# A change to a kernel

A Trainium2 kernel in raw Bass. Each change is traced through the code before it is run; then its result is given, and at the end why.

## The inputs

From the reference program:

~~~python
kernel_name = 'mk_adaln_d1_jaxref_r8_17d791'
~~~

The reference program's inputs, by name, type and shape:

~~~text
L0_attn_hidden: float32 [8, 256, 256]
L0_attn_W_pack: float32 [256, 4096]
L0_attn_W_o: float32 [2048, 256]
L0_attn_conv_k: float32 [8, 2]
L0_attn_conv_v: float32 [8, 2]
L0_ffn_w_norm: float32 [256]
L0_ffn_w_router: float32 [256, 32]
L0_ffn_w_gate: float32 [32, 256, 176]
L0_ffn_w_up: float32 [32, 256, 176]
L0_ffn_w_down: float32 [32, 176, 256]
L0_ffn_sw_gate: float32 [256, 704]
L0_ffn_sw_up: float32 [256, 704]
L0_ffn_sw_down: float32 [704, 256]
L0_ffn_w_shared_gate: float32 [256, 1]
L0_c: float32 [8, 256]
L0_wmod: float32 [256, 1536]
~~~

## The kernel

This version passes the check below. Parts that the changes do not touch are left out, as marked.

~~~python
from contextlib import ExitStack
import concourse.bass as bass
from concourse import mybir
F32 = mybir.dt.float32
F32R = mybir.dt.float32r
I32 = mybir.dt.int32
ALU = mybir.AluOpType
ACT = mybir.ActivationFunctionType
AXX = mybir.AxisListType.X
PN = 128
B, S, H = 8, 256, 256
HC = H // PN
NH, NKV, HD = 16, 8, 128
E, TOPK, F, CAP = 32, 4, 176, 128
FH = F // 2
FS = 704
FT = -(-FS // PN)
FB = (FT - 1) * PN
FR = FS - FB
NPAIR = B // 2
LAST = NPAIR - 1
TOK = 2 * S
TT = TOK // PN
GROUPS = NKV
UNITS = 4 * GROUPS
NU = UNITS * NPAIR
# ... lines 27 to 40 left out
SWC = 2 * FS // SW_PARTS
NSUM = 3
# ... lines 43 to 45 left out
def adaln_block(nc, x, w_pack, w_o, conv_k, conv_v, w_norm, w_router, w_gate, w_up, w_down, sw_gate, sw_up,
                sw_down, w_sgate, c_in, wmod, cos_t, sin_t, mask_t, ident_t, tri_t, ebase_t, out):
    ctx = ExitStack()
    with ctx:
        def sb(name, shape, dt=F32, where=ctx):
            return where.enter_context(nc.sbuf_tensor(name, shape, dt))
        def sem(name):
            return ctx.enter_context(nc.semaphore(name))
        mod_d = nc.dram_tensor("mod_rows", [B, 4 * H], F32, kind="Internal").ap()
        slots_d = nc.dram_tensor("slot_rows", [E * CAP, ROW], F32, kind="Internal").ap()
        acc_d = [nc.dram_tensor(f"expert_sum{i}", [B * S + PN, H], F32, kind="Internal").ap() for i in range(NSUM)]
        base_d = nc.dram_tensor("residual_rows", [B * S, H], F32, kind="Internal").ap()
        xnt_d = nc.dram_tensor("xn_transposed", [NPAIR, PN, 2, HC, TOK], F32, kind="Internal").ap()
# ... lines 59 to 68 left out
        modT = sb("modT", [PN, 4, B])
        scT = sb("scT", [PN, HC, B])
# ... lines 71 to 75 left out
        token_no = sb("token_no", [PN, NPAIR * TT], I32)
        token = sb("token", [PN, NPAIR, TT])
        slot_id = sb("slot_id", [PN, E])
        sgate = sb("sgate", [PN, NPAIR, TT])
        carry = sb("carry", [PN, TT + 1, E])
        att = ExitStack()
        hT_hi = sb("hT_hi", [PN, 2, HC, TOK], F32R, att)
        hT_lo = sb("hT_lo", [PN, 2, HC, TOK], F32R, att)
        hst = sb("hst", [PN, HC, TOK], F32, att)
        qsw = sb("qsw", [PN, NQSW, TOK], F32, att)
        qr = sb("qr", [PN, 2, 2, TOK], F32, att)
        kr = sb("kr", [PN, TOK], F32, att)
        k0 = sb("k0", [PN, 2, S + 1], F32, att)
        v0 = sb("v0", [PN, 2, S + 1], F32, att)
        kc = sb("kc", [PN, 2, TOK], F32, att)
        vT = sb("vT", [PN, TOK], F32, att)
        vN = sb("vN", [PN, 2, TOK], F32, att)
        rows8 = ExitStack()
        c_sb = sb("c_sb", [B, H], F32, rows8)
        sc = sb("sc", [B, H], F32, rows8)
        rows8.close()
# ... lines 97 to 109 left out
        mods = ExitStack()
        wm = sb("wm", [PN, HC, 6 * H], F32, mods)
        mod = sb("mod", [B, 4 * H], F32, mods)
        gabs = sb("gabs", [B, H], F32, mods)
        gsgn = sb("gsgn", [B, H], F32, mods)
        mods.close()
        xnT_hi = sb("xnT_hi", [PN, HC, TOK], F32R, att)
        xnT_lo = sb("xnT_lo", [PN, HC, TOK], F32R, att)
# ... lines 118 to 135 left out
        proj_w = ExitStack()
        w_hi, w_lo, wraw = {}, {}, {}
        for j in W_ORDER:
            w_hi[j] = sb(f"w_hi{j}", [PN, HC, WC], F32R, proj_w)
            raws = ExitStack()
            wraw[j] = sb(f"wraw{j}", [PN, HC, WC], F32, raws)
            raws.close()
            w_lo[j] = sb(f"w_lo{j}", [PN, HC, WC], F32R, proj_w)
        proj_w.close()
        exps = ExitStack()
        sw_hi = sb("sw_hi", [PN, HC, 2 * FS], F32R, exps)
        sw_stack = ExitStack()
        swraw = sb("swraw", [PN, HC, 2 * FS], F32, sw_stack)
        sw_stack.close()
        sw_lo = sb("sw_lo", [PN, HC, 2 * FS], F32R, exps)
        rings = ExitStack()
        wgu = sb("wgu", [PN, RING, 2, HC, F], F32, rings)
        wd = sb("wd", [FH, RING, 2, H], F32, rings)
        rings.close()
        late_sums = sb("late_sums", [PN, NPAIR - 1, NSUM, TT, H], F32, exps)
        exps.close()
# ... lines 157 to 166 stand in the diff
        hh = sb("hh", [PN, 2, F])
        hhT = sb("hhT", [FH, 2, 2 * PN])
# ... lines 169 to 177 stand in the diff
            return ctx.enter_context(nc.psum_tensor(name, [PN, 512], F32))
        PJ = [bank("PJ0"), bank("PJ1")]
        U = [bank("U0"), bank("U1"), bank("U2")]
        OUT = [bank("OUT0"), bank("OUT1")]
        XB = bank("XB")
        SC = (U[0], U[1])
        PT = (U[2], OUT[0])
        YE = (OUT[1], XB)
        DN = (OUT[1], U[2])
        def xnt_bank(p, b):
            return OUT[0] if (p, b) == (LAST, 1) else XB
        GU = ((PJ[0], PJ[1]), (U[0], U[1]))
        GU_FLUSH = (U[2], XB)
        def gu_banks(q, f):
            return GU_FLUSH if (q, f) == (0, 1) else GU[f % 2]
        ld_c, ld_ident, ld_wm, ld_xin, ld_xres, ld_bcm = sem("ld_c"), sem("ld_ident"), sem("ld_wm"), sem("ld_xin"), sem("ld_xres"), sem("ld_bcm")
        ld_wmr, ld_const, ld_wr, ld_wo = sem("ld_wmr"), sem("ld_const"), sem("ld_wr"), sem("ld_wo")
        ld_w = [sem(f"ld_w{j}") for j in range(8)]
        st_mod, st_zero, st_base, st_xnt, st_scat = sem("st_mod"), sem("st_zero"), sem("st_base"), sem("st_xnt"), sem("st_scat")
        silu_done, sct_ps, sct_done, mod_ps, rows_done, mod_done, modt_ps, modt_done = (
            sem(n) for n in ("silu_done", "sct_ps", "sct_done", "mod_ps", "rows_done", "mod_done", "modt_ps", "modt_done"))
        w_hi_done, w_lo_done, wr_hi_done, wr_lo_done, fills = (
            sem(n) for n in ("w_hi_done", "w_lo_done", "wr_hi_done", "wr_lo_done", "fills"))
        dve_own, act_own, pool_own = sem("dve_own"), sem("act_own"), sem("pool_own")
        var1, rstd1_done, xhat_done, ht_ps, ht_used, h_hi_done, h_lo_done = (
            sem(n) for n in ("var1", "rstd1_done", "xhat_done", "ht_ps", "ht_used", "h_hi_done", "h_lo_done"))
        pj_ps, pj_act, pj_dve, t2_done, rope_done, k0_done, kc_done, vt_ps, vn_done = (
            sem(n) for n in ("pj_ps", "pj_act", "pj_dve", "t2_done", "rope_done", "k0_done", "kc_done", "vt_ps", "vn_done"))
        sc_ps, sneg_done, exp_done, rinv_done, norm_done, pt_ps, pt_done, pv_ps, ot_done = (
            sem(n) for n in ("sc_ps", "sneg_done", "exp_done", "rinv_done", "norm_done", "pt_ps", "pt_done", "pv_ps", "ot_done"))
        y_ps, yg_done, x1_done, var2, rstd2_done, h2_done, rms_done, xn_done, base_done = (
            sem(n) for n in ("y_ps", "yg_done", "x1_done", "var2", "rstd2_done", "h2_done", "rms_done", "xn_done", "base_done"))
        xnt_ps, xnt_hi_done, xnt_lo_done, lg_ps, z_done, ex_done, chosen_done, pos_ps, pos_used, route_done, probs_done, carried = (
            sem(n) for n in ("xnt_ps", "xnt_hi_done", "xnt_lo_done", "lg_ps", "z_done", "ex_done", "chosen_done", "pos_ps", "pos_used", "route_done", "probs_done", "carried"))
        ld_gu = [sem(f"ld_gu{i}") for i in range(HALF)]
        ld_wd = [sem(f"ld_wd{i}") for i in range(HALF)]
        ld_xe = [sem(f"ld_xe{i}") for i in range(HALF)]
        xe_ps, xe_done, told, gu_ps, sgl_done, hh_done, hh_ps, hht_done, ye_ps, ye_done = (
            sem(n) for n in ("xe_ps", "xe_done", "told", "gu_ps", "sgl_done", "hh_done", "hh_ps", "hht_done", "ye_ps", "ye_done"))
        ld_sw, ld_swd, ld_gb = sem("ld_sw"), sem("ld_swd"), sem("ld_gb")
        ld_xs = [sem("ld_xs0"), sem("ld_xs1")]
        ld_bas = [sem(f"ld_bas{q}") for q in range(NPAIR)]
        ld_sums = [sem(f"ld_sums{q}") for q in range(NPAIR)]
        st_acc = [sem(f"st_acc{i}") for i in range(NSUM)]
        st_accz = sem("st_accz")
        gated, based = sem("gated"), sem("based")
        st_out = [sem("st_out0"), sem("st_out1")]
# ... lines 225 to 230 stand in the diff
            def __call__(self, ins):
                ins.then_inc(self.own, 1)
                self.n += 1
                self.eng.wait_ge(self.own, self.n)
        W_FIRST = 3
        W_STEPS = (0, 3, 5, 8, 13)
        MOD_STEPS = (14, 17)
        def head_of(l):
            g = l // 4
            return (NH + g, 2 * g, NH + NKV + g, 2 * g + 1)[l % 4]
        def w_chunks(l):
            return W_ORDER.index(head_of(l) * HD // WC) + 1
        def x_pair(p):
            return x[bass.ds(p * TOK, TOK), :].rearrange("(t p) h -> p t h", p=PN)
# ... lines 245 to 255 left out
        def later(n):
            return not isinstance(n, int) or n > 0
# ... lines 258 to 266 left out
        def _(sp):
# ... lines 268 to 300 left out
            def pair_stores(p):
                sp.wait_ge(base_done, 2 * p + 2)
                sp.dma_start(base_d[bass.ds(p * TOK, TOK), :].rearrange("(t p) h -> p t h", p=PN), h2[:, :, :]).then_inc(st_base, 16)
# ... lines 304 to 308 left out
            for d in acc_d:
                sp.dma_start(d.rearrange("(a p) h -> p a h", p=PN),
                             blank[:, 0:H].unsqueeze(1).broadcast_to([PN, B * S // PN + 1, H])).then_inc(st_accz, 16)
            for p in range(NPAIR - 1):
                if p + 2 < NPAIR:
                    next_x(p + 2)
                if p == NPAIR - 2:
                    sp.wait_ge(pj_ps, W_FREE)
                    for at, tail, src in ((0, 2 * FB + FR, sw_gate), (FB, 2 * FB, sw_up)):
                        cols = src.rearrange("(c p) f -> p c f", p=PN)
                        sp.dma_start(swraw[:, :, at:at + FB], cols[:, :, 0:FB]).then_inc(ld_sw, 16)
                        sp.dma_start(swraw[:, :, tail:tail + FR], cols[:, :, FB:FS]).then_inc(ld_sw, 16)
# ... lines 321 to 329 left out
            def gate_up_weights(e, i):
                two = slice(2 * i, 2 * i + 2)
                for g, src in enumerate((w_gate, w_up)):
# ... lines 333 to 338 left out
            sp.wait_ge(y_ps, 2 * NPAIR)
            sp.dma_start(swd[:, 0:FT - 1, :], sw_down[0:(FT - 1) * PN, :].rearrange("(t p) h -> p t h", p=PN)).then_inc(ld_swd, 16)
            sp.dma_start(swd[0:FS - (FT - 1) * PN, FT - 1, :], sw_down[(FT - 1) * PN:FS, :]).then_inc(ld_swd, 16)
# ... lines 342 to 346 left out
            sp.wait_ge(sh_ps, FT)
# ... lines 348 to 350 left out
            def residual(q):
                sp.dma_start(fin[:, q, :, :], base_d[q * TOK:(q + 1) * TOK, :].rearrange("(t p) h -> p t h", p=PN)).then_inc(ld_bas[q], 16)
            sp.wait_ge(st_base, 16 * NPAIR)
            sp.wait_ge(st_xnt, 32 * NPAIR)
            sp.wait_ge(lg_ps, NPAIR)
            sp.dma_start(gball[:, :, :], mod_d[:, 3 * H:4 * H].partition_broadcast(PN)).then_inc(ld_gb, 16)
            for q in range(NPAIR):
                residual(q)
            sp.wait_ge(st_scat, 16 * NPAIR * TT * TOPK)
            for i in range(HALF):
                slot_rows(2 * i, i)
            sp.wait_ge(sh_ps, 2 * FT)
# ... lines 363 to 372 left out
            for i in range(NSUM):
                sp.wait_ge(st_acc[i], 16 * len(range(i, E, NSUM)))
            for q in (0, LAST, 1, 2):
                for i in range(NSUM):
                    sp.dma_start(sums(q, i), acc_d[i][q * TOK:(q + 1) * TOK, :].rearrange("(t p) h -> p t h", p=PN)).then_inc(ld_sums[q], 16)
            for q in range(LAST):
                sp.wait_ge(fin_done[q], 1)
                sp.dma_start(out[q * TOK:(q + 1) * TOK, :].rearrange("(t p) h -> p t h", p=PN), fin[:, q, :, :]).then_inc(st_out[0], 16)
# ... lines 381 to 383 left out
        def _(act):
# ... lines 385 to 395 left out
            def prepare_norm(p):
                act.wait_ge(var1, 2 * p + 2)
                own(act.activation(rstd1[:, 0, :], mv1[:, :, 1], ACT.Ln, bias=LN_EPS))
                act.activation(rstd1[:, 1, :], rstd1[:, 0, :], ACT.Exp, scale=-0.5).then_inc(rstd1_done, 1)
            def prepare_h(p, c, bank):
# ... lines 401 to 403 left out
                for b in range(2):
                    last = act.activation(hst[:, c, b * S:(b + 1) * S], bank[:, b * S:(b + 1) * S], ACT.Identity,
                                          scale=modT[:, 2 + c, 2 * p + b:2 * p + b + 1],
                                          bias=modT[:, c, 2 * p + b:2 * p + b + 1])
                last.then_inc(ht_used, 1)
            def prepare_hi(p, c):
# ... lines 410 to 412 left out
                act.activation(hT_hi[:, p % 2, c, :], hst[:, c, :], ACT.Copy).then_inc(h_hi_done, 1)
            def project(m):
# ... lines 415 to 417 left out
                if r == 2:
                    if m >= 4:
                        act.wait_ge(pj_dve, m - 3)
                    act.activation(v0[:, :, 1:S + 1], pair3(bank[:, :]), ACT.Copy,
                                   scale=cwv[:, 2 * (G % GROUPS):2 * (G % GROUPS) + 1]).then_inc(pj_act, 1)
# ... lines 423 to 427 left out
                act.activation(qsw[0:half, rope % NQSW, :], bank[half:HD, :], ACT.Copy)
                act.activation(qsw[half:HD, rope % NQSW, :], bank[0:half, :], ACT.Copy).then_inc(pj_act, 1)
            def k_tap(G):
# ... lines 431 to 433 left out
                act.activation(k0[:, :, 1:S + 1], pair3(kr[:, :]), ACT.Copy,
                               scale=cwk[:, 2 * (G % GROUPS):2 * (G % GROUPS) + 1]).then_inc(k0_done, 1)
            def exps_of(n):
                act.wait_ge(sneg_done, n + 1)
                for j, (a, z) in enumerate(((0, PN), (PN, 3 * PN))):
                    last = act.activation(U[n % 3][:, a:z], U[n % 3][:, a:z], ACT.Exp, scale=-1.0,
                                          bias=nmax[:, n % 4, j:j + 1], accum_out=rsum[:, n % 4, j:j + 1])
                last.then_inc(exp_done, 1)
            def transposed(n):
# ... lines 443 to 445 left out
                act.activation(pT[:, n % 2, :], U[n % 3][:, 0:3 * PN], ACT.Copy).then_inc(pt_done, 1)
            def v_rows(G):
# ... lines 448 to 450 left out
                act.activation(vN[:, G % 2, :], XB[:, :], ACT.Copy).then_inc(vn_done, 1)
            def w_high(n):
                j = W_ORDER[n]
                act.wait_ge(ld_w[j], 16)
                act.activation(w_hi[j][:, :, :], wraw[j][:, :, :], ACT.Copy).then_inc(w_hi_done, 1)
            def post_std(p, b0, b1):
                act.wait_ge(var2, 2 * p + b1)
                own(act.activation(rstd2[:, 0, 2 * b0:2 * b1], mv2[:, 2 * b0:2 * b1, 1], ACT.Ln, bias=LN_EPS))
                act.activation(rstd2[:, 1, 2 * b0:2 * b1], rstd2[:, 0, 2 * b0:2 * b1], ACT.Exp, scale=-0.5).then_inc(rstd2_done, b1 - b0)
# ... lines 460 to 464 left out
            def post_rms(p):
                own(act.activation(rms[:, 1, :], rms[:, 0, :], ACT.Ln, scale=1.0 / H, bias=RMS_EPS))
                act.activation(rms[:, 2, :], rms[:, 1, :], ACT.Exp, scale=-0.5).then_inc(rms_done, 1)
            def post_xnt(p, b):
# ... lines 469 to 472 left out
                act.activation(xnT_hi[:, :, b * S:(b + 1) * S], xnt_bank(p, b)[:, :].rearrange("p (c s) -> p c s", c=HC), ACT.Copy)\
                   .then_inc(xnt_hi_done, 1)
            def post_exp(p):
                act.wait_ge(z_done, p + 1)
                act.activation(red[:, 2, :], XB[:, 0:TT * LCOL].rearrange("p (t c) -> p t c", c=LCOL)[:, :, E], ACT.Exp, scale=-1.0)
                act.activation(ex[:, :, :], zz[:, :, 0:E], ACT.Exp).then_inc(ex_done, 1)
            def hooks(n):
# ... lines 480 to 483 left out
                if l == 4 and q < NPAIR:
# ... lines 485 to 487 left out
                if q < NPAIR:
# ... lines 489 to 503 left out
            def shared_high(k):
                act.wait_ge(ld_sw, 64)
                act.activation(sw_hi[:, :, k * SWC:(k + 1) * SWC], swraw[:, :, k * SWC:(k + 1) * SWC], ACT.Copy).then_inc(sw_hi_done, 1)
# ... lines 507 to 514 left out
            def mod_rows(j):
                act.wait_ge(mod_ps, j + 1)
                act.activation(mod[:, j * 2 * H:(j + 1) * 2 * H], XB[0:B, :], ACT.Copy).then_inc(rows_done, 1)
            act.wait_ge(ld_const, 128)
            act.wait_ge(fills, 4)
            for n in STEPS:
# ... lines 521 to 525 left out
                    exps_of(n)
                if 0 <= n - 1 < NU:
                    transposed(n - 1)
                if n % 4 == 2 and n + 2 < NU:
                    k_tap((n + 2) // 4)
                if n in W_STEPS:
                    w_high(W_FIRST + W_STEPS.index(n))
                if n in MOD_STEPS:
                    mod_rows(MOD_STEPS.index(n))
                if n == 11:
                    act.wait_ge(ld_wr, 32)
                    act.activation(wr_hi[:, :, :], wr[:, :, :], ACT.Copy).then_inc(wr_hi_done, 1)
                hooks(n)
# ... lines 539 to 553 stand in the diff
                    if n - 1 >= 2:
                        act.wait_ge(hh_done, n - 2)
                    act.activation(sgl[:, (n - 1) % 2, :], SC[(n - 1) % 2][:, 0:F], ACT.Silu).then_inc(sgl_done, 1)
                if 0 <= n - 2 < E:
                    act.wait_ge(hh_ps, n - 1)
                    if n - 2 >= 2:
                        act.wait_ge(ye_ps, n - 3)
# ... lines 561 to 591 stand in the diff
        @block.gpsimd
        def _(pool):
            own = Chain(pool, pool_own)
            pool.memset(blank[:, :], 0.0).then_inc(fills, 1)
            pool.memset(wr[:, :, :], 0.0).then_inc(fills, 1)
            pool.memset(k0[:, :, 0:1], 0.0).then_inc(fills, 1)
            pool.memset(v0[:, :, 0:1], 0.0).then_inc(fills, 1)
            pool.memset(ones[:, :], 1.0).then_inc(fills, 1)
            pool.memset(carry[:, :, :], 0.0).then_inc(fills, 1)
            pool.iota(blank_no[:, :], [[0, 1]], base=B * S, channel_multiplier=1).then_inc(fills, 1)
            pool.iota(token_no[:, :], [[PN, NPAIR * TT]], base=0, channel_multiplier=1).then_inc(fills, 1)
            pool.wait_ge(fills, 8)
            pool.tensor_copy(blank[:, TOKEN:TOKEN + 1], blank_no[:, :]).then_inc(fills, 1)
            pool.tensor_copy(token[:, :, :].rearrange("p q t -> p (q t)"), token_no[:, :]).then_inc(fills, 1)
            def rope(m):
# ... lines 607 to 610 left out
                pool.tensor_tensor(pair3(qsw[:, n % NQSW, :]), pair3(qsw[:, n % NQSW, :]), both(sinT[:, :]),
                                   ALU.mult).then_inc(t2_done, 1)
                pool.wait_ge(t2_done, n + 1)
                pool.wait_ge(pj_dve, m + 1)
                pool.tensor_tensor(rope_buffer(m), rope_buffer(m), qsw[:, n % NQSW, :], ALU.add).then_inc(rope_done, 1)
# ... lines 616 to 622 left out
            def post_x1(p, b):
# ... lines 624 to 626 left out
                pool.tensor_tensor(xres[:, t, :], xres[:, t, :], yg[:, b, :, :], ALU.add).then_inc(x1_done, 1)
            def of_rows(b, part):
                return bcm[:, b, part * H:(part + 1) * H].unsqueeze(1).broadcast_to([PN, 2, H])
            def post_base(p, b):
                h = h2[:, 2 * b:2 * b + 2, :]
                pool.wait_ge(xn_done, 2 * p + (b + 1))
                own(pool.tensor_tensor(h, h, of_rows(b, 3), ALU.mult))
                pool.tensor_tensor(h, h, xres[:, 2 * b:2 * b + 2, :], ALU.add).then_inc(base_done, 1)
# ... lines 635 to 668 left out
            for i, c in enumerate(rest):
                if i < 2:
                    pool.wait_ge(ot_done, NU - 1 + i)
                else:
                    pool.wait_ge(sh_ps, min(i, FT))
# ... lines 674 to 678 left out
            for c in range(TT * TOPK):
                if c in PRODUCT:
                    pool.wait_ge(sh_ps, FT + PRODUCT[c])
                if c in TILE:
                    pool.wait_ge(dn_ps, TT + TILE[c])
                scatter(LAST, c)
            def add_rows(e):
                pool.wait_ge(ye_done, e + 1)
                if e >= NSUM:
                    pool.wait_ge(st_acc[e % NSUM], 16 * (e // NSUM))
                pool.indirect_dma_start(out=acc_d[e % NSUM], out_offset=bass.IndirectOffsetOnAxis(ap=slot_token[:, e:e + 1], axis=0),
                                        in_=ye[:, e % RING, :], in_offset=None, bounds_check=B * S + PN - 1,
                                        oob_is_err=True, compute_op=ALU.add).then_inc(st_acc[e % NSUM], 16)
            def gate_of(q):
                return gball[:, 2 * q:2 * q + 2, :].unsqueeze(2).broadcast_to([PN, 2, 2, H])
# ... lines 694 to 700 stand in the diff
                pool.wait_ge(ld_bas[q], 16)
                pool.tensor_tensor(fin[:, q, :, :], fin[:, q, :, :], rows_q, ALU.add).then_inc(based, 1)
            pool.wait_ge(st_accz, 16 * NSUM)
            for e in range(E):
                add_rows(e)
                if e == 4:
                    pool.wait_ge(ld_gb, 16)
                if e in (4, 12):
                    with_shared((e - 4) // 8)
            def combine(q):
                a = sums(q, 0)
                pool.wait_ge(ld_sums[q], 16 * NSUM)
                for i in range(1, NSUM):
                    own(pool.tensor_tensor(a, a, sums(q, i), ALU.add))
                own(pool.tensor_tensor(batches(a), batches(a), gate_of(q), ALU.mult))
                f = fin[:, q, :, :]
                if q == 1:
                    pool.tensor_tensor(f, f, a, ALU.add).then_inc(fin_done[q], 1)
                else:
# ... lines 720 to 726 stand in the diff
        def _(dve):
            own = Chain(dve, dve_own)
            dve.wait_ge(sct_ps, 1)
            dve.tensor_copy(scT[:, :, :], U[0][:, 0:HC * B].rearrange("p (c b) -> p c b", b=B)).then_inc(sct_done, 1)
            def mod_features():
                dve.wait_ge(modt_ps, 1)
                by_k = U[1][:, 0:4 * B].rearrange("p (k b) -> p k b", b=B)
                dve.tensor_copy(modT[:, 0:2, :], by_k[:, 0:2, :])
                dve.tensor_scalar(modT[:, 2:4, :], by_k[:, 2:4, :], 1.0, None, ALU.add).then_inc(modt_done, 1)
            def bounded_gate(part):
                gate = mod[:, part * H:(part + 1) * H]
                own(dve.scalar_tensor_tensor(gabs[:, :], gate, -1.0, gate, ALU.mult, ALU.max))
                own(dve.tensor_scalar(gabs[:, :], gabs[:, :], 0.25, None, ALU.max))
                own(dve.tensor_scalar(gsgn[:, :], gate, 0.0, 2.0, ALU.is_ge, ALU.mult))
                own(dve.scalar_tensor_tensor(gate, gsgn[:, :], -1.0, gabs[:, :], ALU.add, ALU.mult))
# ... lines 742 to 750 left out
            def prepare_norm(p, b):
                if b == 0:
                    dve.wait_ge(rstd1_done, p + 1)
                for t in range(2 * b, 2 * b + 2):
                    last = dve.tensor_scalar(xin[:, t, :], xin[:, t, :], mv1[:, t, 0:1], rstd1[:, 1, t:t + 1],
                                             ALU.subtract, ALU.mult)
                last.then_inc(xhat_done, 1)
            def prepare_lo(p, c):
                dve.wait_ge(h_hi_done, HC * p + (c + 1))
                dve.tensor_tensor(hT_lo[:, p % 2, c, :], hst[:, c, :], hT_hi[:, p % 2, c, :].bitcast(F32),
                                  ALU.subtract).then_inc(h_lo_done, 1)
            def project(m):
# ... lines 763 to 765 left out
                if r == 2:
                    if G >= 1:
                        dve.wait_ge(vt_ps, G)
                    dve.scalar_tensor_tensor(pair3(vT[:, :]), pair3(PJ[m % 2][:, :]), cwv[:, 2 * g + 1:2 * g + 2],
                                             v0[:, :, 0:S], ALU.mult, ALU.add).then_inc(pj_dve, 1)
                    return
                dve.tensor_tensor(pair3(rope_buffer(m)), pair3(PJ[m % 2][:, :]), both(cosT[:, :]), ALU.mult).then_inc(pj_dve, 1)
            def k_conv(G):
                g = G % GROUPS
                dve.wait_ge(k0_done, G + 1)
                dve.scalar_tensor_tensor(pair3(kc[:, G % 2, :]), pair3(kr[:, :]), cwk[:, 2 * g + 1:2 * g + 2],
                                         k0[:, :, 0:S], ALU.mult, ALU.add).then_inc(kc_done, 1)
            def scores(n):
                dve.wait_ge(sc_ps, n + 1)
                for j, (a, z) in enumerate(((0, PN), (PN, 3 * PN))):
                    last = dve.tensor_tensor_reduce(out=U[n % 3][:, a:z], in0=U[n % 3][:, a:z], in1=mask[:, a:z],
                                                    scale=-float(HD) ** -0.5, scalar=3.4e38, op0=ALU.add, op1=ALU.min,
                                                    accum_out=nmax[:, n % 4, j:j + 1])
                last.then_inc(sneg_done, 1)
            def normalise(n):
# ... lines 786 to 788 left out
                for j, (a, z) in enumerate(((0, PN), (PN, 3 * PN))):
                    last = dve.tensor_scalar(prob[:, n % 2, a:z], U[n % 3][:, a:z], rinv[:, n % 4, j:j + 1], None, ALU.mult)
# ... lines 791 to 794 left out
            def w_low(n):
                j = W_ORDER[n]
                dve.wait_ge(w_hi_done, n + 1)
                dve.tensor_tensor(w_lo[j][:, :, :], wraw[j][:, :, :], w_hi[j][:, :, :].bitcast(F32),
                                  ALU.subtract).then_inc(w_lo_done, 1)
            def post_gate(p, b):
# ... lines 801 to 803 left out
                dve.tensor_tensor(yg[:, b, :, :], OUT[b][:, :].rearrange("p (t h) -> p t h", h=H),
                                  bcm[:, b, 0:H].unsqueeze(1).broadcast_to([PN, 2, H]), ALU.mult).then_inc(yg_done, 1)
            def last_x1(b):
                t = slice(2 * b, 2 * b + 2)
                if b == 0:
                    dve.wait_ge(ld_xres, 16 * NPAIR)
                dve.wait_ge(yg_done, 2 * LAST + (b + 1))
                dve.tensor_tensor(xres[:, t, :], xres[:, t, :], yg[:, b, :, :], ALU.add).then_inc(x1_done, 1)
# ... lines 812 to 819 left out
            def post_h2(p, b):
# ... lines 821 to 823 left out
                for t in range(2 * b, 2 * b + 2):
                    last = dve.scalar_tensor_tensor(h2[:, t, :], xres[:, t, :], mv2[:, t, 0:1], bcm[:, b, 2 * H:3 * H],
                                                    ALU.subtract, ALU.mult)
                own(last)
                for t in range(2 * b, 2 * b + 2):
                    last = dve.scalar_tensor_tensor(h2[:, t, :], h2[:, t, :], rstd2[:, 1, t:t + 1], bcm[:, b, H:2 * H],
                                                    ALU.mult, ALU.add)
                last.then_inc(h2_done, 1)
            def post_xn(p, b):
# ... lines 833 to 837 left out
                for t in range(2 * b, 2 * b + 2):
                    last = dve.scalar_tensor_tensor(xn[:, p % 2, t, 0:H], h2[:, t, :], rms[:, 2, t:t + 1], wnorm[:, :],
                                                    ALU.mult, ALU.mult)
                last.then_inc(xn_done, 1)
            def post_xnt(p, b):
                dve.wait_ge(xnt_hi_done, 2 * p + (b + 1))
                cols = slice(b * S, (b + 1) * S)
                dve.tensor_tensor(xnT_lo[:, :, cols], xnt_bank(p, b)[:, :].rearrange("p (c s) -> p c s", c=HC),
                                  xnT_hi[:, :, cols].bitcast(F32), ALU.subtract).then_inc(xnt_lo_done, 1)
            def post_logits(p):
# ... lines 848 to 850 left out
                own(dve.tensor_tensor(zz[:, :, 0:E], logits, red[:, 0, :].unsqueeze(2).broadcast_to([PN, TT, E]), ALU.subtract))
                dve.tensor_scalar(zz[:, :, 0:E], zz[:, :, 0:E], PROB_FLOOR, None, ALU.max).then_inc(z_done, 1)
            def post_choice(p):
# ... lines 854 to 861 left out
                for t in range(1, TT):
                    last = dve.tensor_tensor(carry[:, t, :], carry[:, t - 1, :], chosen[:, t - 1, :], ALU.add)
# ... lines 864 to 866 left out
            def post_probs(p):
                dve.wait_ge(ex_done, p + 1)
                own(dve.tensor_reduce(red[:, 1, :], ex[:, :, :], AXX, ALU.add))
                own(dve.reciprocal(red[:, 3, :], red[:, 1, :]))
                dve.tensor_tensor(xn[:, p % 2, :, H:H + E], ex[:, :, :], red[:, 3, :].unsqueeze(2).broadcast_to([PN, TT, E]), ALU.mult).then_inc(probs_done, 1)
                own(dve.tensor_scalar(red[:, 2, :], red[:, 2, :], 1.0, None, ALU.add))
                dve.reciprocal(sgate[:, p, :], red[:, 2, :])
            def post_slots(p):
                dve.wait_ge(pos_ps, p + 1)
                pos = XB[:, 256:256 + TT * E].rearrange("p (t e) -> p t e", e=E)
                own(dve.scalar_tensor_tensor(kept[:, :, :], pos, float(CAP), chosen[:, :, :], ALU.is_lt, ALU.mult))
                dve.scalar_tensor_tensor(key[:, :, :], pos, float(E), slot_id[:, :].unsqueeze(1).broadcast_to([PN, TT, E]),
                                         ALU.mult, ALU.add).then_inc(pos_used, 1)
                dve.wait_ge(pos_used, p + 1)
                own(dve.tensor_tensor(key[:, :, :], key[:, :, :], kept[:, :, :], ALU.mult))
            def post_keys(p):
# ... lines 883 to 887 left out
                own(dve.tensor_scalar(late[:, :, :], key8[:, :, 0:TOPK], 0.0, float(SKIP), ALU.is_equal, ALU.mult))
                dve.scalar_tensor_tensor(sidx[:, :].rearrange("p (t k) -> p t k", k=TOPK), key8[:, :, 0:TOPK], -1.0,
                                         late[:, :, :], ALU.add, ALU.add).then_inc(route_done, 1)
            def post_carry(p):
                dve.tensor_tensor(carry[:, 0, :], carry[:, TT - 1, :], chosen[:, TT - 1, :], ALU.add).then_inc(carried, 1)
            def first_pair(n):
# ... lines 894 to 901 left out
                if n == 21:
                    dve.tensor_scalar(mod[:, 2 * H:3 * H], mod[:, 2 * H:3 * H], 1.0, None, ALU.add).then_inc(mod_done, 1)
                if n == 12:
                    dve.wait_ge(wr_hi_done, 1)
                    dve.tensor_tensor(wr_lo[:, :, :], wr[:, :, :], wr_hi[:, :, :].bitcast(F32), ALU.subtract).then_inc(wr_lo_done, 1)
                if n == 13:
                    own(dve.tensor_scalar(slot_id[:, :], ebase[:, :], 1.0 / CAP, 1.0 - 1.0 / CAP, ALU.mult, ALU.add))
# ... lines 909 to 911 left out
            def hooks(n):
                p, l = post_step(n)
                q, _ = next_step(n)
                if q < NPAIR:
# ... lines 916 to 946 left out
            def shared_low(k):
                dve.wait_ge(sw_hi_done, k + 1)
                dve.tensor_tensor(sw_lo[:, :, k * SWC:(k + 1) * SWC], swraw[:, :, k * SWC:(k + 1) * SWC],
                                  sw_hi[:, :, k * SWC:(k + 1) * SWC].bitcast(F32), ALU.subtract).then_inc(sw_lo_done, 1)
# ... lines 951 to 965 left out
                if 0 <= n - 2 < NU:
                    head_out(n - 2)
                if n % 4 == 3 and n + 1 < NU:
                    k_conv((n + 1) // 4)
                if 0 <= n + 3 < NU:
                    project(n + 3)
                if 0 <= n < NU:
                    normalise(n)
                if 0 <= n < UNITS:
                    first_pair(n)
                if 0 <= n < NU:
                    hooks(n)
# ... lines 978 to 986 stand in the diff
            post_gate(LAST, 1)
            last_x1(0)
# ... lines 989 to 1002 stand in the diff
            post_choice(LAST)
# ... lines 1004 to 1011 stand in the diff
                    if n >= 2:
                        dve.wait_ge(gu_ps, n - 1)
                    dve.tensor_copy(xeT[:, n % 2, :], PJ[n % 2][:, 0:H]).then_inc(xe_done, 1)
                    if n % 2 == 0:
                        i = n % RING
                        flat = xe[:, :, :].rearrange("p i r -> p (i r)")
                        at = i * ROW + H + n
                        dve.wait_ge(ld_xe[i // 2], 16 * (n // RING + 1))
                        dve.tensor_copy(slot_w[:, n:n + 2], flat[:, at:at + ROW + 2:ROW + 1])
                        dve.tensor_copy(slot_token[:, n:n + 2], xe[:, i:i + 2, TOKEN]).then_inc(told, 1)
                if 0 <= n - 1 < E:
                    dve.wait_ge(sgl_done, n)
                    if n - 1 >= 2:
                        dve.wait_ge(hh_ps, n - 2)
                    dve.tensor_tensor(hh[:, (n - 1) % 2, :], SC[(n - 1) % 2][:, F:2 * F], sgl[:, (n - 1) % 2, :],
                                      ALU.mult).then_inc(hh_done, 1)
                if 0 <= n - 3 < E:
# ... lines 1029 to 1031 left out
                    if e >= RING:
                        dve.wait_ge(st_acc[(e - RING) % NSUM], 16 * ((e - RING) // NSUM + 1))
                    dve.tensor_scalar(ye[:, e % RING, :], YE[e % 2][:, 0:H], slot_w[:, e:e + 1], None, ALU.mult).then_inc(ye_done, 1)
            def combine(q, step):
                a = sums(q, 0)
                if step < NSUM - 1:
                    if step == 0:
                        dve.wait_ge(ld_sums[q], 16 * NSUM)
                    own(dve.tensor_tensor(a, a, sums(q, step + 1), ALU.add))
                elif step == NSUM - 1:
                    a4 = a.rearrange("p (b t) h -> p b t h", b=2)
                    own(dve.tensor_tensor(a4, a4, gball[:, 2 * q:2 * q + 2, :].unsqueeze(2).broadcast_to([PN, 2, 2, H]), ALU.mult))
                else:
                    f = fin[:, q, :, :]
                    if q == 0:
                        dve.wait_ge(based, 1)
                    else:
                        dve.wait_ge(ld_bas[q], 16)
                    last = dve.tensor_tensor(f, f, a, ALU.add)
                    if q == 0:
                        last.then_inc(fin_done[0], 1)
                    else:
# ... lines 1054 to 1066 stand in the diff
                if t >= 2:
                    combine(LAST, t - 2)
# ... lines 1069 to 1081 stand in the diff
            def halves(out_ap, pieces, hi_lo):
                (w1, w2), (x1, x2) = hi_lo
                steps = [(c, a, b_) for c in range(pieces) for a, b_ in ((w1, x1), (w1, x2), (w2, x1))]
                for n, (c, a, b_) in enumerate(steps):
                    last = pe.matmul(out_ap, a(c), b_(c), start=(n == 0), stop=(n == len(steps) - 1))
                return last
            pe.wait_ge(silu_done, 1)
            pe.wait_ge(ld_ident, 16)
            for c in range(HC):
                last = pe.transpose(U[0][:, c * B:(c + 1) * B], sc[:, c * PN:(c + 1) * PN], ident[0:B, 0:B])
            last.then_inc(sct_ps, 1)
            pe.wait_ge(sct_done, 1)
            pe.wait_ge(ld_wm, 16)
            for k in range(4):
                for c in range(HC):
                    last = pe.matmul(U[1][:, k * B:(k + 1) * B], wm[:, c, k * PN:(k + 1) * PN], scT[:, c, :],
# ... lines 1098 to 1132 left out
            def v_transpose(G):
# ... lines 1134 to 1137 left out
                if g == 3 and p + 1 < NPAIR:
# ... lines 1139 to 1179 left out
            def post_xnt(p, b):
# ... lines 1181 to 1183 left out
                if b == 0 and p == LAST:
                    pe.wait_ge(hs_done, 2)
# ... lines 1186 to 1207 left out
            def hooks(n):
# ... lines 1209 to 1211 left out
                if q < NPAIR:
# ... lines 1213 to 1232 left out
            def mod_rows(j):
                pe.wait_ge(ld_wmr, 16)
                for c in range(HC):
                    last = pe.matmul(XB[0:B, :], scT[:, c, :], wm[:, c, 2 * H + j * 2 * H:2 * H + (j + 1) * 2 * H],
                                     start=(c == 0), stop=(c == HC - 1))
                last.then_inc(mod_ps, 1)
            def gate_up(q, f):
                if f == 0:
                    pe.wait_ge(ld_xs[q % 2], 32 * (q // 2 + 1))
                if f >= 2 or later(q):
                    pe.wait_ge(hs_done, FT * q + (f - 1))
                gate, up = gu_banks(q, f)
                for off, bk in ((f * PN, gate), (FB + f * PN, up)) if f < FT - 1 else ((2 * FB, up),):
                    cols = slice(off, off + PN)
                    last = halves(bk[:, :], HC,
                                  ((lambda c: sw_hi[:, c, cols], lambda c: sw_lo[:, c, cols]),
                                   (lambda c: xs_hi[:, q % 2, c, :], lambda c: xs_lo[:, q % 2, c, :])))
# ... lines 1250 to 1264 stand in the diff
                    pe.wait_ge(ld_wo, 16)
                if n == UNITS:
                    pe.wait_ge(wr_lo_done, 1)
                    pe.wait_ge(fills, 6)
                if n == 0:
                    pe.wait_ge(ld_const, 128)
                if 0 <= n < NU:
                    scores(n)
                if 0 <= n - 2 < NU:
                    weighted_v(n - 2)
                if 0 <= n - 3 < NU:
                    output(n - 3)
# ... lines 1277 to 1323 left out
                    if e % 2 == 0:
                        pe.wait_ge(ld_wd[i // 2], 16 * (e // RING + 1))
                    if e >= 2:
                        pe.wait_ge(ye_done, e - 1)
                    for c in range(2):
                        last = pe.matmul(YE[e % 2][:, 0:H], hhT[:, e % 2, c * PN:(c + 1) * PN], wd[:, i, c, :],
                                         start=(c == 0), stop=(c == 1))
                    last.then_inc(ye_ps, 1)
            gate_up(0, 2)
            pe.wait_ge(ot_done, NU)
            for f in range(3, FT):
                gate_up(0, f)
# ... lines 1336 to 1342 stand in the diff
            post_prefix(LAST)
            down(0, 2)
            down(0, 3)
            for f in range(FT):
                gate_up(1, f)
            for t in range(TT):
                down(1, t)
            for n in range(E + 3):
                if n == 1:
                    pe.wait_ge(hs_done, 2 * FT)
                if n == 2:
                    pe.wait_ge(pos_used, NPAIR)
                    pe.wait_ge(shrow_done, 2 * TT)
                expert_slot(n)
            for q in range(2, NPAIR):
                for f in range(FT):
# ... lines 1359 to 1366 left out
_OUTS = [((B, S, H), 'float32')]
# ... lines 1368 to 1379 left out
def kernel(**inputs):
# ... lines 1381 to 1387 left out
    for n, a in enumerate(host):
        if n == 0:
            a = a.reshape(B * S, H)
# ... lines 1391 to 1393 left out
    out = nc.dram_tensor("out_0_dram", (B * S, H), _mybir.dt.float32, kind="ExternalOutput").ap()
    adaln_block(nc, *args, out)
    r = _run(nc, [arrays], core_ids=[0])
    return r.results[0]["out_0_dram"].reshape(B, S, H)
~~~

## The check

Each version is built for the chip and then run in the instruction-level simulator with its race detector on. The run must end, and the outputs must be finite and agree with the reference within bounds. A version can fail by a data race, a semaphore race, a deadlock, NaN or inf, wrong values, a read of memory that it has not written, or a refusal by the build. The simulator fills memory that was never written with NaN and refuses most reads of bytes that still belong to an earlier tile.

## Change 1, to the kernel above

~~~diff
--- before.py
+++ after.py
@@ -157,10 +157,20 @@
         att.close()
         xs_hi = sb("xs_hi", [PN, 2, HC, TOK], F32R)
         xs_lo = sb("xs_lo", [PN, 2, HC, TOK], F32R)
-        hs = sb("hs", [PN, FT, TOK])
+        hs_hi = sb("hs_hi", [PN, FT, TOK], F32R)
+        hs_lo = sb("hs_lo", [PN, FT, TOK], F32R)
         sg2 = sb("sg2", [PN, 2, TOK])
-        swd = sb("swd", [PN, FT, H])
-        shrow = sb("shrow", [PN, NPAIR * TT, H])
+        raw_d = ExitStack()
+        swd = sb("swd", [PN, FT, H], F32, raw_d)
+        raw_d.close()
+        shrow = sb("shrow", [PN, 2 * TT, H])
+        swd_hi = sb("swd_hi", [PN, FT, H], F32R)
+        swd_lo = sb("swd_lo", [PN, FT, H], F32R)
+        gball = sb("gball", [PN, B, H])
+        fin = sb("fin", [PN, NPAIR, TT, H])
+        sums_at = ExitStack()
+        first_sums = sb("first_sums", [PN, NSUM, TT, H], F32, sums_at)
+        sums_at.close()
         xe = sb("xe", [PN, RING, ROW])
         xeT = sb("xeT", [PN, 2, H])
         sgl = sb("sgl", [PN, 2, F])
@@ -169,9 +179,6 @@
         ye = sb("ye", [PN, RING, H])
         slot_w = sb("slot_w", [PN, E])
         slot_token = sb("slot_token", [PN, E], I32)
-        gball = sb("gball", [PN, B, H])
-        fin = sb("fin", [PN, NPAIR, TT, H])
-        first_sums = sb("first_sums", [PN, NSUM, TT, H])
         def sums(q, i):
             return first_sums[:, i, :, :] if q == 0 else late_sums[:, q - 1, i, :, :]
         def bank(name):
@@ -225,6 +232,8 @@
         fin_done = [sem(f"fin_done{q}") for q in range(NPAIR)]
         sw_hi_done, sw_lo_done, sh_ps, sg2_done, hs_done, dn_ps, shrow_done = (
             sem(n) for n in ("sw_hi_done", "sw_lo_done", "sh_ps", "sg2_done", "hs_done", "dn_ps", "shrow_done"))
+        hs_hi_done, hs_lo_done, swd_hi_done, swd_lo_done = (
+            sem(n) for n in ("hs_hi_done", "hs_lo_done", "swd_hi_done", "swd_lo_done"))
         class Chain:
             def __init__(self, eng, own):
                 self.eng, self.own, self.n = eng, own, 0
@@ -539,15 +548,25 @@
             def silu_of(q, f):
                 act.wait_ge(sh_ps, FT * q + (f + 1))
                 if f >= 2 or later(q):
-                    act.wait_ge(hs_done, FT * q + (f - 1))
+                    act.wait_ge(hs_lo_done, FT * q + (f - 1))
                 gate, up = gu_banks(q, f)
                 if f < FT - 1:
                     act.activation(sg2[:, f % 2, :], gate[:, :], ACT.Silu).then_inc(sg2_done, 1)
                 else:
                     act.activation(sg2[0:FR, f % 2, :], up[FR:2 * FR, :], ACT.Silu).then_inc(sg2_done, 1)
+            def hidden_high(q, f):
+                fw = min(PN, FS - f * PN)
+                act.wait_ge(hs_done, FT * q + (f + 1))
+                if f == 0 and later(q):
+                    act.wait_ge(dn_ps, TT * q)
+                act.activation(hs_hi[0:fw, f, :], sg2[0:fw, f % 2, :], ACT.Copy).then_inc(hs_hi_done, 1)
+            def down_high():
+                act.wait_ge(ld_swd, 32)
+                act.activation(swd_hi[:, 0:FT - 1, :], swd[:, 0:FT - 1, :], ACT.Copy)
+                act.activation(swd_hi[0:FR, FT - 1, :], swd[0:FR, FT - 1, :], ACT.Copy).then_inc(swd_hi_done, 1)
             def shared_rows(q, t):
                 act.wait_ge(dn_ps, TT * q + (t + 1))
-                act.activation(shrow[:, TT * q + t, :], DN[t % 2][:, 0:H], ACT.Copy, scale=sgate[:, q, t:t + 1]).then_inc(shrow_done, 1)
+                act.activation(shrow[:, TT * (q % 2) + t, :], DN[t % 2][:, 0:H], ACT.Copy, scale=sgate[:, q, t:t + 1]).then_inc(shrow_done, 1)
             def expert_slot(n):
                 if 0 <= n - 1 < E:
                     act.wait_ge(gu_ps, n)
@@ -561,31 +580,44 @@
                     act.activation(hhT[:, (n - 2) % 2, :], PT[(n - 2) % 2][0:FH, 0:2 * PN], ACT.Copy).then_inc(hht_done, 1)
             silu_of(0, 0)
             silu_of(0, 1)
+            hidden_high(0, 0)
             silu_of(0, 2)
+            hidden_high(0, 1)
             act.preload_act_table_set("natural_log_exp_and_others")
             post_std(LAST, 0, 2)
             silu_of(0, 3)
+            hidden_high(0, 2)
+            down_high()
             post_squares(LAST, 0)
             post_squares(LAST, 1)
             act.preload_act_table_set("natural_log_exp_and_others")
             post_rms(LAST)
             silu_of(0, 4)
+            hidden_high(0, 3)
             silu_of(0, 5)
+            hidden_high(0, 4)
+            hidden_high(0, 5)
             post_xnt(LAST, 0)
             post_xnt(LAST, 1)
             shared_rows(0, 0)
             post_exp(LAST)
             for t in range(1, TT):
                 shared_rows(0, t)
-            for f in range(FT):
-                silu_of(1, f)
+            for f in range(FT + 1):
+                if f < FT:
+                    silu_of(1, f)
+                if f > 0:
+                    hidden_high(1, f - 1)
             for t in range(TT):
                 shared_rows(1, t)
             for n in range(E + 3):
                 expert_slot(n)
             for q in range(2, NPAIR):
-                for f in range(FT):
-                    silu_of(q, f)
+                for f in range(FT + 1):
+                    if f < FT:
+                        silu_of(q, f)
+                    if f > 0:
+                        hidden_high(q, f - 1)
             for t in range(TT):
                 act.wait_ge(fin_done[LAST], t + 1)
                 act.dma_start(rows(out, LAST * TOK + t * PN), fin[:, LAST, t, :]).then_inc(st_out[1], 16)
@@ -694,7 +726,7 @@
             def batches(ap):
                 return ap.rearrange("p (b t) h -> p b t h", b=2)
             def with_shared(q):
-                rows_q = shrow[:, TT * q:TT * (q + 1), :]
+                rows_q = shrow[:, TT * (q % 2):TT * (q % 2 + 1), :]
                 pool.wait_ge(shrow_done, TT * (q + 1))
                 pool.tensor_tensor(batches(rows_q), batches(rows_q), gate_of(q), ALU.mult).then_inc(gated, 1)
                 pool.wait_ge(gated, q + 1)
@@ -720,7 +752,7 @@
                     pool.wait_ge(ld_bas[q], 16)
                     own(pool.tensor_tensor(f, f, a, ALU.add))
                     pool.wait_ge(shrow_done, TT * (q + 1))
-                    pool.tensor_tensor(f, f, shrow[:, TT * q:TT * (q + 1), :], ALU.add).then_inc(fin_done[q], 1)
+                    pool.tensor_tensor(f, f, shrow[:, TT * (q % 2):TT * (q % 2 + 1), :], ALU.add).then_inc(fin_done[q], 1)
             combine(1)
             combine(2)
         @block.vector
@@ -978,9 +1010,18 @@
             def hidden(q, f):
                 fw = min(PN, FS - f * PN)
                 dve.wait_ge(sg2_done, FT * q + (f + 1))
-                if f == 0 and later(q):
-                    dve.wait_ge(dn_ps, TT * q)
-                dve.tensor_tensor(hs[0:fw, f, :], gu_banks(q, f)[1][0:fw, :], sg2[0:fw, f % 2, :], ALU.mult).then_inc(hs_done, 1)
+                g = sg2[0:fw, f % 2, :]
+                dve.tensor_tensor(g, gu_banks(q, f)[1][0:fw, :], g, ALU.mult).then_inc(hs_done, 1)
+            def hidden_low(q, f):
+                fw = min(PN, FS - f * PN)
+                dve.wait_ge(hs_hi_done, FT * q + (f + 1))
+                dve.tensor_tensor(hs_lo[0:fw, f, :], sg2[0:fw, f % 2, :], hs_hi[0:fw, f, :].bitcast(F32),
+                                  ALU.subtract).then_inc(hs_lo_done, 1)
+            def down_low():
+                dve.wait_ge(swd_hi_done, 1)
+                dve.tensor_tensor(swd_lo[:, 0:FT - 1, :], swd[:, 0:FT - 1, :], swd_hi[:, 0:FT - 1, :].bitcast(F32), ALU.subtract)
+                dve.tensor_tensor(swd_lo[0:FR, FT - 1, :], swd[0:FR, FT - 1, :], swd_hi[0:FR, FT - 1, :].bitcast(F32),
+                                  ALU.subtract).then_inc(swd_lo_done, 1)
             hidden(0, 0)
             post_gate(LAST, 0)
             hidden(0, 1)
@@ -989,14 +1030,21 @@
             last_x1(1)
             post_stats(LAST, 0)
             post_stats(LAST, 1)
+            hidden_low(0, 0)
             hidden(0, 2)
+            hidden_low(0, 1)
             post_h2(LAST, 0)
             post_h2(LAST, 1)
             hidden(0, 3)
+            hidden_low(0, 2)
+            down_low()
             post_xn(LAST, 0)
             post_xn(LAST, 1)
             hidden(0, 4)
+            hidden_low(0, 3)
             hidden(0, 5)
+            hidden_low(0, 4)
+            hidden_low(0, 5)
             post_xnt(LAST, 0)
             post_xnt(LAST, 1)
             post_logits(LAST)
@@ -1004,8 +1052,11 @@
             post_probs(LAST)
             post_slots(LAST)
             post_keys(LAST)
-            for f in range(FT):
-                hidden(1, f)
+            for f in range(FT + 1):
+                if f < FT:
+                    hidden(1, f)
+                if f > 0:
+                    hidden_low(1, f - 1)
             def expert_slot(n):
                 if n < E:
                     dve.wait_ge(xe_ps, n + 1)
@@ -1054,13 +1105,17 @@
                         own(last)
             def shared_rows(q, t):
                 dve.wait_ge(dn_ps, TT * q + (t + 1))
-                dve.scalar_tensor_tensor(shrow[:, TT * q + t, :], DN[t % 2][:, 0:H], sgate[:, q, t:t + 1],
+                dve.scalar_tensor_tensor(shrow[:, TT * (q % 2) + t, :], DN[t % 2][:, 0:H], sgate[:, q, t:t + 1],
                                          gball[:, 2 * q + t // 2, :], ALU.mult, ALU.mult).then_inc(shrow_done, 1)
             for n in range(E + 3):
                 expert_slot(n)
             dve.wait_ge(ld_gb, 16)
-            for f in range(FT):
-                hidden(2, f)
+            for f in range(FT + 1):
+                if f < FT:
+                    hidden(2, f)
+                if f > 0:
+                    hidden_low(2, f - 1)
+            dve.wait_ge(based, 2)
             for t in range(TT):
                 shared_rows(2, t)
                 combine(0, t)
@@ -1069,13 +1124,16 @@
             hidden(LAST, 0)
             combine(LAST, 2)
             hidden(LAST, 1)
+            hidden_low(LAST, 0)
             combine(LAST, 3)
-            for f in range(2, FT):
-                hidden(LAST, f)
+            for f in range(2, FT + 1):
+                if f < FT:
+                    hidden(LAST, f)
+                hidden_low(LAST, f - 1)
             for t in range(TT):
                 shared_rows(LAST, t)
                 dve.wait_ge(shrow_done, TT * LAST + (t + 1))
-                dve.tensor_tensor(fin[:, LAST, t, :], fin[:, LAST, t, :], shrow[:, TT * LAST + t, :],
+                dve.tensor_tensor(fin[:, LAST, t, :], fin[:, LAST, t, :], shrow[:, TT * (LAST % 2) + t, :],
                                   ALU.add).then_inc(fin_done[LAST], 1)
         @block.tensor
         def _(pe):
@@ -1250,15 +1308,16 @@
                 last.then_inc(sh_ps, 1)
             def down(q, t):
                 if t == 0:
-                    pe.wait_ge(hs_done, FT * (q + 1) - 1)
+                    pe.wait_ge(hs_lo_done, FT * (q + 1) - 1)
                 if t >= 2 or later(q):
                     pe.wait_ge(shrow_done, TT * q + (t - 1))
                 for f in range(FT):
                     fw = min(PN, FS - f * PN)
                     if t == 0 and f == FT - 1:
-                        pe.wait_ge(hs_done, FT * (q + 1))
-                    last = pe.matmul(DN[t % 2][:, 0:H], hs[0:fw, f, t * PN:(t + 1) * PN], swd[0:fw, f, :],
-                                     start=(f == 0), stop=(f == FT - 1))
+                        pe.wait_ge(hs_lo_done, FT * (q + 1))
+                    for i, (h, w) in enumerate(((hs_hi, swd_hi), (hs_hi, swd_lo), (hs_lo, swd_hi))):
+                        last = pe.matmul(DN[t % 2][:, 0:H], h[0:fw, f, t * PN:(t + 1) * PN], w[0:fw, f, :],
+                                         start=(f == 0 and i == 0), stop=(f == FT - 1 and i == 2))
                 last.then_inc(dn_ps, 1)
             for n in STEPS:
                 if n == 3:
@@ -1336,7 +1395,7 @@
             post_xnt(LAST, 0)
             pe.wait_ge(yg_done, 2 * NPAIR)
             post_xnt(LAST, 1)
-            pe.wait_ge(ld_swd, 32)
+            pe.wait_ge(swd_lo_done, 1)
             down(0, 0)
             post_logits(LAST)
             down(0, 1)
~~~

### Trace

1. Hunks in order.
- Allocation: `hs` becomes `hs_hi`/`hs_lo` (F32R). `swd` gets a closed stack, so `shrow` (now 2*TT rows) lies over it. `swd_hi`/`swd_lo` are new. `gball` and `fin` move ahead of `xe`. `first_sums` gets a closed stack, so `xe` and its successors lie over it.
- Second hunk removes the old `gball`, `fin`, `first_sums`. Third adds four semaphores.
- ACT: `silu_of` waits on `hs_lo_done`. `hidden_high` and `down_high` are new. `shared_rows` indexes by `q % 2`.
- Pool: `with_shared` and `combine` index by `q % 2`.
- DVE: `hidden` writes in place in `sg2`. `hidden_low` and `down_low` are new, and `based` is waited for at 2. The loops are interleaved.
- PE: `down` does three matmuls per piece after `hs_lo_done`, and the `ld_swd` wait becomes `swd_lo_done`.

2. Space, in bytes per partition from the start of the freed `att` area. Before: xs 16384, hs 12288, sg2 4096, swd 6144, shrow 16384, small expert buffers 7168 (xeT, sgl, hh, hhT, slots), gball 8192, fin 16384, first_sums 12288 = 99328, plus xe and ye. After: xs 16384, hs pair 24576, sg2 4096, shrow 8192 (covers swd's 6144), swd pair 12288, gball 8192, fin 16384 = 90112, then 7168 plus xe and ye. That gives 97280 plus xe and ye, so the top falls by 2048 as long as that tail exceeds 12288. Growth into `sw_hi` is not suggested. The printed semaphores count about 139, plus 4, under the 256 on the core, of which some are reserved.

3. `shrow` over `swd`. Could row 0 be written while `swd` is still read? `down_high` reads it on ACT and `down_low` on DVE, ending with `swd_lo_done`. PE waits `pe.wait_ge(swd_lo_done, 1)` before `down(0, 0)`, and ACT's `shared_rows(0, 0)` waits `dn_ps` >= 1. Both readers precede the write. The last piece is loaded, split and multiplied only on partitions 0:64 (FR = 704 - 640 = 64), so no unwritten partition is read.

4. `first_sums` over `xe`, `xeT` and so on. SP loads it after all `st_acc[i]` reach their totals. Each accumulate was issued after `ye_done >= e+1`, which follows PE's expert matmuls and DVE's reads of `xe`. All 32 experts are therefore finished. Closed.

5. `sg2` slots. silu(0,2) waits `hs_lo_done >= 1`, which is low(0,0), last reader of slot 0. silu(1,0) waits 5 = low(0,4), slot 0. silu(1,1) waits 6 = low(0,5), slot 1. silu(3,2) waits 19 = low(3,0). ACT's own read in `hidden_high` is covered, because `hidden_low` waits `hs_hi_done`. DVE's read of its own product in `hidden_low` follows `hs_done` through ACT and back, so the same-engine read-after-write hazard that the Trainium skill gives for VectorE has a semaphore chain here.

6. `hs_hi`/`hs_lo` reuse. The old DVE wait `dn_ps >= TT*q` is gone from `hidden`. It now stands in `hidden_high` at f == 0: q=1 waits 4, q=3 waits 12. `hidden_low` writes `hs_lo` only after `hs_hi_done >= FT*q+1`, so it inherits that order. Later f follow in ACT order. PE reads both halves after `hs_lo_done` 5 then 6 for q=0, and that implies the highs.

7. Deadlock in the q=0 tail. ACT: silu00, silu01, high00 (hs 1), silu02 (sh 3, lo 1). DVE: hidden00, gates, hidden01, x1, stats, low00, which need nothing from silu02. PE's `gate_up(0,2)` needs hs 1 and `gate_up(0,3)` needs hs 2. Then hidden02 gives hs 3, high01 gives low01, `post_std` feeds `post_h2`, silu03 (lo 2) feeds hidden03, and high02 feeds low02. `down_high` needs `ld_swd` 32, issued by SP after `y_ps` 8; `down_low` follows. Squares and rms need h2, already produced. silu04 needs lo 3 (low02), silu05 needs lo 4 (low03, before hidden05). high04 and high05 then release low04 and low05. No cycle.

8. Deadlock in later pairs. For q=1, iteration f has ACT silu f then high f-1, and DVE hidden f then low f-1. silu12 needs lo 7 = low10, issued before hidden12. `gate_up(1,2)` needs hs 7. For LAST: hidden0, hidden1, low0, then f=2..6 gives hidden 2..5 and low 1..5, six lows in all. high(3,0) needs `dn_ps` 12; down(2,2) and down(2,3) need `shrow_done` 9 and 10, given by DVE's `shared_rows(2, ...)` first. It drains.

9. `shrow` reuse. q=2 overwrites rows 0..3 and q=3 rows 4..7. Does Pool still read q=0 or q=1 there? `with_shared(0)` and `(1)` run at e=4 and e=12 and each increments `based` once; `dve.wait_ge(based, 2)` stands before `shared_rows(2, 0)`. Pool's `combine(2)` reads rows 0..3, while LAST writes only 4..7. `down(0..1)` do not read `shrow`. Closed.

10. PSUM and operands. `hidden` has one PSUM input and writes SBUF. PE's bank reuse still goes by `hs_done`, incremented once the `up` bank has been read, and `gate` was read by ACT before. In `down`, start holds only at f=0, i=0 and stop at f=5, i=2: one group of 18 matmuls per DN bank, 256 fp32 columns. F32R operands are written directly with that dtype by ACT and DVE, as `sw_hi`/`sw_lo` are. The dropped lo*lo term is small. Copy appears as filler in every table set per the Trainium skill, so the added copies need no set switch.

11. New places over old `att` buffers. `hs_hi` keeps 16384..28672, and `hs_lo` takes 28672..40960, first written after `last_x1(1)`, when attention is over. `sg2` is now at 40960..45056, first written after `exps_of(NU-1)`. With NQSW=2 this covers `kc` and the start of `vT`, while `vN` begins at 45120. `kc`'s last reader, scores(NU-1), precedes through `sc_ps` and `sneg_done`. NQSW itself is left out; larger values move `vN` further away.

12. Is `swd_hi`/`swd_lo` at 53248..65536 over something alive, such as `xnT_hi`, which `post_xnt(LAST)` writes after `down_high`? `xnT_hi` comes after `vN` (ends 49216 with NQSW=2) plus left-out lines 97 to 109. Similarly `gball`/`fin` at 65536..90112 load after `lg_ps` 4 rather than after `st_scat`, and whether `xn` lies there is not printed. Those lines are left out; no printed line shows a collision.

13. Weighing. No printed line gives a fault. The riskiest new accesses are the early writes of `swd_hi`/`swd_lo` into freed attention space, whose cover is in part left out. A failure there would be a race. The riskiest fully visible access is `shared_rows(2, ...)` over rows of q=0, closed by `dve.wait_ge(based, 2)`. A pass is the forecast.

Verdict before the run: it passes the check (chance of passing: 70 in 100).

### Result

The version passed the check. It also gave the right result on a Trainium2 chip.

## Why change 1 passed

A near version failed with a data race:

~~~text
RaceCondition: Single-core race (core 0)
WRITE(first_sums) without proper synchronization with prior op READ(sw_hi) which is PE instruction #2764, but this WRITE is only synchronized with PE instructions through #2762. The current op is SDMA packets on HWDGE queue of SP (qSPDynamicHW) engines 0,1,2,3,4,5,6,7,8,9,10,11,12,13,14,15 (#133 on engine 0).
Prior Instruction I-9984 :  PE Matmult out=[dt.float32@PJ0_set:[[512, 128], [1, 512]]] in=[dt.float32r@xs_lo_set:[[2048, 128], [1, 512]], dt.float32r@sw_hi_set:[[2816, 128], [1, 128]]] start_tensor_calc=False stop_tensor_calc=False tile_size=(128, 128) tile_position=(0, 0) 
[cut]
~~~

From that version to this one:

~~~diff
--- before.py
+++ after.py
@@ -169,4 +169,7 @@
         gball = sb("gball", [PN, B, H])
         fin = sb("fin", [PN, NPAIR, TT, H])
+        sums_at = ExitStack()
+        first_sums = sb("first_sums", [PN, NSUM, TT, H], F32, sums_at)
+        sums_at.close()
         xe = sb("xe", [PN, RING, ROW])
         xeT = sb("xeT", [PN, 2, H])
@@ -177,5 +180,4 @@
         slot_w = sb("slot_w", [PN, E])
         slot_token = sb("slot_token", [PN, E], I32)
-        first_sums = sb("first_sums", [PN, NSUM, TT, H])
         def sums(q, i):
             return first_sums[:, i, :, :] if q == 0 else late_sums[:, q - 1, i, :, :]
~~~

Storage from the freed `att` start must end before live `sw_hi`, which the pairs 2 and 3 `gate_up` matmuls read after the experts. Excluding `xe` and `ye`, the original kernel uses 99328 bytes per partition. The near version, with `first_sums` last, uses 90112 + 7168 + 12288 = 109568, which is 10240 more. Its SP load then wrote bytes of `sw_hi`. SP waits for `st_acc[i]`, which covers the expert matmuls but not the later `gate_up` reads. The message shows this: WRITE(first_sums) was ordered only through PE #2762, while PE #2764 was reading `sw_hi` into PJ0, likely in a `gate_up` of pair 2 or 3.

The passing version opens `sums_at`, places `first_sums` at 90112, and calls `sums_at.close()`, so `xe` and its successors reuse those bytes. The total is 97280 plus `xe` and `ye`, 2048 below the original. In the original, the smaller total kept `first_sums` off `sw_hi`.

The new overlap is safe: `sp.wait_ge(st_acc[i], 16 * len(range(i, E, NSUM)))` requires every expert's accumulate, which follows `ye_done` and all uses of the expert buffers. The code and message decide this. The Trainium skill adds that a DMA's full semaphore increment means its data has landed.

The trace in hindsight. The forecast was right. Step 2 decided it: it added the bytes, found the top 2048 lower than before, and so saw no growth into `sw_hi`. Step 4 closed the new overlap of `first_sums` with `xe` and its successors. One detail of step 11 is loose: by its own offsets, with `NQSW` at 2, `sg2` at 40960..45056 covers only the end of `kc` (38976..43072) and all but the last 64 bytes of `vT` (43072..45120), not just its start, and the step names no last reader of `vT`. Step 2's count of about 139 semaphores rests on the value of `HALF`, which is left out. Steps 11 and 12 assumed `NQSW` of 2 and left the buffers of omitted lines open; the passing run and the right result on the chip leave no observed fault in `swd_hi`, `swd_lo`, `gball` or `fin` there.

To carry over. When buffers placed over a freed region grow or move, add the bytes up to the next live buffer, and check that the last-placed buffer's write waits for every reader of whatever it reaches. When a stack is closed so later buffers share its bytes, check that the late load waits for all their users.
